# A change to a kernel

A Trainium2 kernel in raw Bass. Each change is traced through the code before it is run; then its result is given, and at the end why.

## The inputs

From the reference program:

~~~python
kernel_name = 'mk_adaln_ffn_d2_seqx_r4_22ac69'
~~~

The reference program's inputs, by name, type and shape:

~~~text
x: float32 [8, 256, 512]
cond_2048: float32 [8, 512]
L0_cond_W_emb: float32 [512, 1024]
L0_cond_b_emb: float32 [1024]
L0_cond_g_norm: float32 [512]
L0_cond_W_qkv: float32 [512, 1536]
L0_cond_g_q: float32 [32]
L0_cond_g_k: float32 [32]
L0_cond_W_out: float32 [512, 512]
L0_ffn_w_up_q: int32 [2048, 512]
L0_ffn_w_up_scale: float32 [2048, 8]
L0_ffn_b_up: float32 [2048]
L0_ffn_w_up_lora_a: float32 [512, 16]
L0_ffn_w_up_lora_b: float32 [16, 2048]
L0_ffn_w_down_q: int32 [512, 2048]
L0_ffn_w_down_scale: float32 [512, 32]
L0_ffn_b_down: float32 [512]
L0_ffn_w_down_lora_a: float32 [2048, 16]
L0_ffn_w_down_lora_b: float32 [16, 512]
L1_cond_coupling: float32 [512, 512]
L1_cond_bias: float32 [512]
L1_ffn_Wr: float32 [512, 8]
L1_ffn_Wg: float32 [8, 512, 352]
L1_ffn_Wu: float32 [8, 512, 352]
L1_ffn_Wd: float32 [8, 352, 512]
L1_ffn_Sg: float32 [512, 1408]
L1_ffn_Su: float32 [512, 1408]
L1_ffn_Sd: float32 [1408, 512]
L1_ffn_Wsg: float32 [512, 1]
~~~

## The kernel

This version passes the check below. Parts that the changes do not touch are left out, as marked.

~~~python
import math
import concourse.bass as bass
from concourse import mybir
from contextlib import ExitStack
F32, F16, BF16, I32 = mybir.dt.float32, mybir.dt.float16, mybir.dt.bfloat16, mybir.dt.int32
ALU = mybir.AluOpType
ACT = mybir.ActivationFunctionType
AX = mybir.AxisListType
P = 128
E1, F1, FS = 8, 352, 1408
LANES = P // E1
TE = F1 // LANES
# ... lines 13 to 15 left out
B, T, N = 8, 256, 512
NC = N // P
HEADS, DH = 16, 32
HPC = P // DH
# ... lines 20 to 23 left out
PIECE = 1024
PIECES = 2 * NC * H0 // PIECE
DT, EPSILON, ALPHA, BETA, CLAMP = 0.01, 0.08, 0.7, 0.8, 20.0
def scan_parts(carry):
# ... lines 28 to 36 left out
    part("chi", NC, N, dtype=F16)
    part("clo", NC, N, dtype=F16)
# ... lines 39 to 47 left out
    part("ident", P)
    part("zeros", 512, dtype=BF16)
    return parts
def layer0(nc, dram, xs, wk, w_qkv, w_split, carry):
    ctx = ExitStack()
    with ctx:
        sb = lambda n, s, d=F32: ctx.enter_context(nc.sbuf_tensor(n, s, d))
        sem = lambda n: ctx.enter_context(nc.semaphore(n))
        w_emb = sb("w_emb", [P, NC, 2 * N])
        early = w_emb[:].rearrange("p c n -> p (c n)")
        qk = early[:, 0:2 * NC * T].rearrange("p (c a t) -> p c a t", a=2, t=T)
        pr = early[:, 2048:4096].rearrange("p (u a t) -> p u a t", u=HPC, a=2)
        w_out = sb("w_out", [P, NC, N])
        w_up = sb("w_up", [P, NC, 2, H0], F16)
        w_dn = sb("w_dn", [P, HC, 2, N], F16)
        hid = sb("hid", [P, HC, 2, T], F16)
        parts_mem = sb("parts_mem", [P, 6 * N])
# ... lines 65 to 70 left out
        Z = scan_parts(carry)
        kp = Z["kp"]
        coefs = linear_terms()
        sq = xn = work[:, 0:1024].rearrange("p (c t) -> p c t", c=NC)
# ... lines 75 to 77 left out
        prT = work[:, 1024:3072].rearrange("p (u a t) -> p u a t", u=HPC, a=2)
        v = work[:, 3072:4096].rearrange("p (a n) -> p a n", a=2)
        vecs = sb("vecs", [P, 64])
        condT = vecs[:, 0:NC * B].rearrange("p (c b) -> p c b", b=B)
        b_emb, g_norm = vecs[:, 32:40], vecs[:, 40:44]
        b_up, b_dn, b_scan, g_q, g_k = vecs[:, 44:60], sb("b_dn", [P, NC]), sb("b_scan", [P, NC]), vecs[:, 60:61], vecs[:, 61:62]
        eps = vecs[:, 62:63]
        ones = sb("ones", [P, P])
        headones = sb("headones", [P, P])
        ident = sb("ident", [P, P])
        ss = sb("ss", [P, 2 * NC, B])
        amp = sb("amp", [P, NC, B])
        bias2 = sb("bias2", [P, NC])
        rs = sb("rs", [P, 2, T])
        nmax = sb("nmax", [P, HPC, 2])
# ... lines 93 to 96 left out
        kd = [fs[:, 23:24], fs[:, 24:25]]
        psum_e = sb("psum_e", [P, HEADS, 2])
        rinv = sb("rinv", [P, HEADS, 2])
        late = sb("late", [P, N + H0 + NC * T])
        x1s = late[:, 0:NC * T].bitcast(F16).rearrange("p (c h t) -> p c h t", c=NC, h=2)
        oT = late[:, N + H0:].rearrange("p (c t) -> p c t", c=NC)
        lora_up, lora_dn = late[0:R, 0:N + H0], late[32:32 + R, 0:N + H0]
        part_in = [parts_mem[:, a * N:(a + 1) * N] for a in range(3)] + [late[:, 1152:1152 + N], late[:, 1664:1664 + N]]
        part_out = [parts_mem[:, (3 + a) * N:(4 + a) * N].bitcast(F16).rearrange("p (h n) -> p h n", h=2) for a in range(3)]
        third = late[:, 2176:2176 + N // 2].bitcast(F16)
        largest = late[:, NC * T:NC * T + 3 * TILES]
        bank = [ctx.enter_context(nc.psum_tensor(f"l0bank{i}", [P, 512], F32)) for i in range(8)]
        X, Ob, D = bank[0:4], bank[4:6], bank[6:8]
        G, Rb = X[0:2], X[2:4]
# ... lines 111 to 118 stand in the diff
        S = {n: sem("l0_" + n) for n in names}
        block = ctx.enter_context(nc.Block())
        xv = xs[:, 0:NC * B * T].rearrange("p (c b t) -> p c b t", c=NC, b=B)
        codes_in = [S["codes0"], S["codes1"], S["codes2"]]
        part_loaded, part_stored = [S[f"part_in{a}"] for a in range(5)], [S[f"part_out{a}"] for a in range(3)]
        PARTS, DEPTH = 3 * TILES, 5
        SLOTS = NC + HEADS
        def spread(first, count, at, early, stop):
            if at < NC:
                lo, hi = at * early, (at + 1) * early
            else:
                rest = count - NC * early
                lo, hi = (NC * early + rest * (at - NC + k) // HEADS for k in (0, 1))
            return [n for n in range(first + lo, first + hi) if n < stop]
# ... lines 133 to 140 left out
        def split_piece(h):
            if h < PIECES // 2:
                cols = slice(h % 2 * PIECE, h % 2 * PIECE + PIECE)
                return lambda low: w_up[:, h // 2, low, cols], scales[h % 3]
            hc = 2 * (h - PIECES // 2)
            return lambda low: w_dn[:, hc:hc + 2, low, :], scales[h % 3].rearrange("p (a n) -> p a n", a=2)
        @block.sync
        def _(sp):
# ... lines 149 to 151 left out
            sp.dma_start(w_emb[:], dram["w_emb"]).then_inc(S["emb_in"], 16)
# ... lines 153 to 156 left out
            for h in range(PIECES):
# ... lines 158 to 160 left out
                if h < PIECES // 2:
# ... lines 162 to 166 left out
                else:
                    hc = 2 * (h - PIECES // 2)
                    sp.dma_start(codes[u], dram["dn_q"][:, hc:hc + 2, :].rearrange("p a n -> p (a n)")).then_inc(codes_in[u], 16)
                    for a in range(2):
                        for half in range(2):
                            sp.dma_start(scales[u][half * 64:half * 64 + 64, a * N:(a + 1) * N],
# ... lines 173 to 177 left out
            def load_part(n):
# ... lines 179 to 181 left out
                sp.dma_start(part_in[n % DEPTH], dram["w_tiles"][tile, :, a * N:(a + 1) * N]).then_inc(part_loaded[n % DEPTH], 16)
            def store_part(n):
                tile, a = n // 3, n % 3
                sp.wait_ge(S["part_done"], PARTS + n + 1)
                sp.dma_start(w_split[tile, :, a * 2 * N:(a + 1) * 2 * N], part_out[a].rearrange("p h n -> p (h n)")).then_inc(part_stored[a], 16)
            def store_third(tile):
                sp.wait_ge(S["part_third"], tile + 1)
                sp.dma_start(w_split[tile, :, 6 * N:7 * N], third).then_inc(S["third_out"], 16)
            sp.wait_ge(S["split"], PIECES)
# ... lines 191 to 200 left out
            sp.dma_start(w_qkv[:, :, 0:N], dram["coupling"]).then_inc(S["coupling_in"], 16)
            sp.wait_ge(S["d_x1"], B)
# ... lines 203 to 208 left out
        def _(pl):
            pl.memset(ones[:], 1.0).then_inc(S["gch"], 1)
            pl.memset(ident[:], 0.0).then_inc(S["gch"], 1)
            pl.memset(headones[:], 1.0).then_inc(S["gch"], 1)
            pl.memset(eps, 1e-6).then_inc(S["gch"], 1)
            pl.wait_ge(S["gch"], 4)
            pl.affine_select(out=ident[:], in_=ident[:], compare_op=ALU.not_equal, fill=1.0, base=0,
                             pattern=[[-1, P]], channel_multiplier=1).then_inc(S["gch"], 1)
            hv = headones[:].rearrange("p (h d) -> p h d", d=DH)
            pl.affine_select(out=hv, in_=hv, compare_op=ALU.is_ge, fill=0.0, base=0,
                             pattern=[[-DH, HPC], [0, DH]], channel_multiplier=1).then_inc(S["gch"], 1)
            pl.wait_ge(S["gch"], 6)
            pl.affine_select(out=hv, in_=hv, compare_op=ALU.is_ge, fill=0.0, base=DH - 1,
                             pattern=[[DH, HPC], [0, DH]], channel_multiplier=-1).then_inc(S["eye"], 1)
            pl.wait_ge(S["d_bounds"], 1)
            pl.partition_all_reduce(fs[:, 0:7], fs[:, 0:7], P, bass.bass_isa.ReduceOp.max).then_inc(S["g_bounds"], 1)
            for h in range(PIECES):
                half, full = split_piece(h)
                pl.wait_ge(S["a_whi"], h + 1)
# ... lines 228 to 233 left out
            def batch(b):
                if b == 1:
                    pl.wait_ge(S["xs_in"], 16)
                pl.wait_ge(S["d_xn"], b + 1)
                for c in range(NC):
                    slot = xv[:, c, b, :]
                    ins = pl.tensor_scalar(slot, slot, bias2[:, c:c + 1], None, ALU.add)
# ... lines 241 to 245 left out
                pl.wait_ge(S["d_span"], b + 1)
                pl.partition_all_reduce(span, span, P, bass.bass_isa.ReduceOp.max).then_inc(S["g_span"], 1)
# ... lines 248 to 251 left out
            def link(ins):
                steps[0] += 1
                ins.then_inc(S["gmax"], 1)
                pl.wait_ge(S["gmax"], steps[0])
            link(pl.partition_all_reduce(wk[:, 2:3], wk[:, 2:3], P, bass.bass_isa.ReduceOp.max))
            link(pl.tensor_scalar(wk[:, 2:3], wk[:, 2:3], 2.0 ** -100, None, ALU.max))
            ki = wk[:].bitcast(I32)
            link(pl.tensor_scalar(ki[:, 2:3], ki[:, 2:3], 2.0 ** -23, None, ALU.mult))
            link(pl.tensor_scalar(ki[:, 0:1], ki[:, 2:3], -2.0 ** 23, float((254 + 13) << 23), ALU.mult, ALU.add))
            link(pl.tensor_scalar(ki[:, 1:2], ki[:, 2:3], 2.0 ** 23, float((13 + Q_BITS) << 23), ALU.mult, ALU.subtract))
# ... lines 262 to 264 left out
            pl.wait_ge(S["d_x1"], B)
# ... lines 266 to 278 left out
            pl.memset(xs[:, NC * B * T:], 0.0)
            pl.memset(Z["ident"], 0.0).then_inc(S["coef"], 1)
            pl.wait_ge(S["coef"], 1)
            pl.affine_select(out=Z["ident"], in_=Z["ident"], compare_op=ALU.not_equal, fill=1.0, base=0,
# ... lines 283 to 287 left out
        def _(act):
            act.dma_start(xv[:, :, 0, :], dram["x"][:, :, 0, :]).then_inc(S["x_in"], 16)
            nc.scalar.preload_act_table_set("natural_log_exp_and_others")
            def squares(b):
                act.activation(sq[:], xv[:, :, b, :], ACT.Square).then_inc(S["a_sqx"], 1)
# ... lines 293 to 298 left out
            def relu(n, j):
                act.wait_ge(S["p_up"], n * RELUS + j + 1)
                for i in range(2):
                    half = D[j % 2][:, i * T:(i + 1) * T]
                    ins = act.activation(half, half, ACT.Relu, bias=bsc[:, 2 * j + i:2 * j + i + 1])
                ins.then_inc(S["a_relu"], 1)
                act.wait_ge(S["a_relu"], n * RELUS + j + 1)
                act.activation(hid[:, 2 * j:2 * j + 2, 0, :], D[j % 2][:].rearrange("p (a t) -> p a t", a=2), ACT.Copy).then_inc(S["a_up"], 1)
            def weights_high(h):
                half, full = split_piece(h)
                act.wait_ge(S["stage"], h + 1)
                act.activation(half(0), full, ACT.Copy).then_inc(S["a_whi"], 1)
            def high(n):
                if n == 0:
                    act.wait_ge(S["wscale"], 1)
                tile, a, load = n // 3, n % 3, PARTS + n
                act.wait_ge(part_loaded[load % DEPTH], 16 * (load // DEPTH + 1))
                if tile:
                    act.wait_ge(part_stored[a], 16 * tile)
                    if a == 2:
                        act.wait_ge(S["part_third"], tile)
# ... lines 320 to 326 stand in the diff
                ffn = b > 0
                def relus(parts):
                    for part in parts:
                        if ffn and part < HC and part % 2:
                            relu(b - 1, part // 2)
                def highs(at):
                    for n in split_parts(b, at):
                        high(n)
                def square(c):
                    act.wait_ge(S["p_qk"], b * NC + c + 1)
                    act.activation(sqh[:, c % 2], G[c % 2][:].rearrange("p (a t) -> p a t", a=2), ACT.Square).then_inc(S["a_sq"], 1)
                def values():
                    for i in range(2):
                        act.wait_ge(S["p_v"], b * 2 + i + 1)
                        act.activation(v[:, i, :], Ob[i][:], ACT.Copy).then_inc(S["a_v"], 1)
                if ffn:
                    act.wait_ge(S["d_scale"], b)
                    act.activation(x1s[:, :, 0, :], x1, ACT.Identity, scale=r_).then_inc(S["a_x1"], 1)
                    values()
                square(0)
                for c in range(NC):
# ... lines 348 to 350 left out
                    if ffn and c == 0:
                        act.wait_ge(S["d_x1"], b)
                    act.activation(rh[:, c % 2], Rb[c % 2][:].rearrange("p (a t) -> p a t", a=2), ACT.Ln, scale=1.0 / DH, bias=eps).then_inc(S["achain"], 1)
                    act.wait_ge(S["achain"], b * 5 + 2 + c)
                    act.activation(rh[:, c % 2], rh[:, c % 2], ACT.Exp, scale=-0.5).then_inc(S["a_hr"], 1)
                    if not ffn and c:
                        weights_high(c - 1)
                    relus(ffn_qk[c])
                    highs(c)
                if not ffn:
                    values()
                    weights_high(NC - 1)
                def exps(h):
                    act.wait_ge(S["d_max"], b * HEADS + h + 1)
                    for qc in range(2):
# ... lines 366 to 396 stand in the diff
            act.wait_ge(S["d_scale"], B)
            act.activation(x1s[:, :, 0, :], x1, ACT.Identity, scale=r_).then_inc(S["a_x1"], 1)
            for j in range(RELUS):
                relu(B - 1, j)
            nc.scalar.preload_act_table_set("exp_and_others")
        @block.tensor
        def _(pe):
            mm = nc.tensor.matmul
# ... lines 405 to 411 stand in the diff
            pe.wait_ge(S["emb_in"], 16)
            pe.wait_ge(S["vec_in"], 48)
            for m in range(2 * NC):
                for k in range(NC):
                    ins = mm(Ob[1][:, m * B:(m + 1) * B], w_emb[:, k, m * P:(m + 1) * P], condT[:, k, :], start=(k == 0), stop=(k == NC - 1))
            ins.then_inc(S["mm_ss"], 1)
            pe.wait_ge(S["qkv_in"], 16)
            pe.wait_ge(S["amps"], 1)
            def lora(h):
                if h == 0:
                    pe.wait_ge(S["lora_ok"], 1)
                else:
                    pe.wait_ge(S["stage"], h)
                for i in range(2):
                    if h < PIECES // 2:
                        c, col = h // 2, N + h % 2 * PIECE + i * 512
                        a, bb = lora_up[:, c * P:(c + 1) * P], lora_up[:, col:col + 512]
                    else:
                        hc = 2 * (h - PIECES // 2) + i
                        a, bb = lora_dn[:, hc * P:(hc + 1) * P], lora_dn[:, H0:H0 + N]
                    ins = mm(D[i][:], a, bb, start=True, stop=True)
                ins.then_inc(S["mm_lora"], 1)
            def ffn_part(n, part):
                if part < HC:
                    j = part // 2
                    if part in (0, 2):
                        pe.wait_ge(S["d_x2"], 2 * n + 1 + part // 2)
                    if part == 0:
                        pe.wait_ge(S["d_x1"], n + 1)
                    if part % 2 == 0 and j >= 2:
                        pe.wait_ge(S["d_up"], n * RELUS + j - 1)
                    for k in range(NC):
                        for w, q in ((0, 0), (0, 1), (1, 0)):
                            ins = mm(D[j % 2][:, (part % 2) * T:(part % 2 + 1) * T], w_up[:, k, w, part * P:(part + 1) * P], x1s[:, k, q, :],
# ... lines 446 to 448 left out
                else:
                    m, quarter = (part - HC) // 4, (part - HC) % 4
                    if part == HC:
                        pe.wait_ge(S["d_up"], n * RELUS + RELUS - 1)
                    if part == HC + 3:
                        pe.wait_ge(S["d_up"], n * RELUS + RELUS)
                    for k in range(4 * quarter, 4 * quarter + 4):
                        for w, q in ((0, 0), (0, 1), (1, 0)):
                            ins = mm(D[m // 2][:, (m % 2) * T:(m % 2 + 1) * T], w_dn[:, k, w, m * P:(m + 1) * P], hid[:, k, q, :],
# ... lines 458 to 460 left out
            def batch(b, ffn, more):
                pe.wait_ge(S["d_xn"], b + 1)
                def values(after):
                    for i in range(2):
                        for k in range(NC):
                            ins = mm(Ob[i][:], xn[:, k, i * P:(i + 1) * P], w_qkv[:, k, 2 * N:3 * N], start=(k == 0), stop=(k == NC - 1))
# ... lines 467 to 469 left out
                def head_norm(c):
                    pe.wait_ge(S["a_sq"], b * NC + c + 1)
                    if c >= 2:
                        pe.wait_ge(S["a_hr"], b * NC + c - 1)
                    mm(Rb[c % 2][:], headones[:], sqh[:, c % 2].rearrange("p a t -> p (a t)"), start=True, stop=True).then_inc(S["p_hr"], 1)
                if ffn:
                    values(lambda: None)
                for c in range(NC):
                    if c >= 2:
                        pe.wait_ge(S["d_qk"], b * NC + c - 1)
                    for a in range(2):
                        for k in range(NC):
                            ins = mm(G[c % 2][:, a * T:(a + 1) * T], w_qkv[:, k, a * N + c * P:a * N + (c + 1) * P], xn[:, k, :],
# ... lines 483 to 486 left out
                    if not ffn:
                        lora(c)
                    if ffn and c < NC - 1:
                        for part in ffn_qk[c]:
                            ffn_part(b - 1, part)
                if ffn:
                    ffn_part(b - 1, ffn_qk[-1][0])
                    head_norm(NC - 1)
                    for part in ffn_qk[-1][1:]:
                        ffn_part(b - 1, part)
                else:
                    values(lambda: head_norm(NC - 1))
                def scores(c):
                    if c == 0:
                        pe.wait_ge(S["d_qk"], b * NC + NC)
                    else:
                        pe.wait_ge(S["d_pt"], b * HEADS + HPC * c)
                    for qc in range(2):
                        for j in range(HPC):
                            r = DH * j
# ... lines 507 to 513 stand in the diff
                    ins.then_inc(S["p_t"], 1)
                def weighted(c):
# ... lines 516 to 523 stand in the diff
                            ins = mm(Ob[c % 2][DH * j:DH * (j + 1), 0:T], v[:, kc, n:n + DH], prT[:, j, kc, :], start=(kc == 0), stop=(kc == 1))
                    ins.then_inc(S["p_pv"], 1)
                for c in range(NC):
# ... lines 527 to 534 stand in the diff
                    for j in range(HPC):
                        if not ffn and HPC * c + j + NC < PIECES:
                            lora(HPC * c + j + NC)
# ... lines 538 to 543 stand in the diff
                        ffn_part(b - 1, part)
# ... lines 545 to 551 stand in the diff
                    if m % 2:
                        ins.then_inc(S["p_wo"], 1)
            batch(0, False, True)
            with pe.Fori(1, B - 1) as b:
                batch(b, True, True)
            batch(B - 1, True, False)
            for part in range(2 * HC):
                ffn_part(B - 1, part)
        @block.vector
        def _(dve):
            count = [0]
            def link(ins):
                count[0] += 1
                ins.then_inc(S["chain"], 1)
                dve.wait_ge(S["chain"], count[0])
            dve.sem_inc(S["d_x2"], 2)
            dve.wait_ge(S["vec_in"], 48)
            dve.tensor_reduce(fs[:, 6:7], b_up, AX.X, ALU.max, apply_absolute_value=True)
            dve.wait_ge(S["bounds_in"], 16)
            for i, (lo, hi) in enumerate(((0, 1), (1, 2), (2, 2.5), (2.5, 4.5), (4.5, 6.5), (6.5, 7))):
                ins = dve.tensor_reduce(fs[:, i:i + 1], bounds[:, int(lo * P):int(hi * P)], AX.X, ALU.max, apply_absolute_value=True)
            ins.then_inc(S["d_bounds"], 1)
            dve.wait_ge(S["mm_ss"], 1)
            link(dve.tensor_tensor(ss[:], Ob[1][:, 0:2 * NC * B].rearrange("p (m b) -> p m b", b=B), b_emb.unsqueeze(2).to_broadcast([P, 2 * NC, B]), ALU.add))
            link(dve.scalar_tensor_tensor(amp[:], ss[:, 0:NC, :], 1.0, g_norm.unsqueeze(2).to_broadcast([P, NC, B]), ALU.add, ALU.mult))
            link(dve.tensor_scalar(bias2[:], b_scan[:], ALPHA / BETA, None, ALU.subtract))
            link(dve.tensor_tensor(bias2[:], bias2[:], b_dn[:], ALU.add))
            dve.scalar_tensor_tensor(g_q, g_q, DH ** -0.5, g_k, ALU.mult, ALU.mult).then_inc(S["amps"], 1)
            def weight_scales():
                dve.wait_ge(S["g_bounds"], 1)
                ki = fs[:].bitcast(I32)
                pairs = fs[:, 2:6].rearrange("p (a b) -> p a b", b=2)
                link(dve.tensor_tensor(fs[:, 7:9], pairs[:, :, 0], pairs[:, :, 1], ALU.mult))
                link(dve.tensor_scalar(fs[:, 7:9], fs[:, 7:9], float(R), None, ALU.mult))
                link(dve.scalar_tensor_tensor(fs[:, 9:11], fs[:, 0:2], 7.5, fs[:, 7:9], ALU.mult, ALU.add))
                link(dve.tensor_scalar(fs[:, 9:11], fs[:, 9:11], 2.0 ** -60, None, ALU.max))
                link(dve.tensor_scalar(ki[:, 11:13], ki[:, 9:11], 0x7F800000, None, ALU.bitwise_and))
                link(dve.reciprocal(fs[:, 13:15], fs[:, 11:13]))
                link(dve.tensor_scalar(swu, fs[:, 13:14], 2.0, None, ALU.mult))
                link(dve.tensor_scalar(swd, fs[:, 14:15], 2.0 ** 13, None, ALU.mult))
                link(dve.tensor_tensor(kw, fs[:, 11:12], fs[:, 12:13], ALU.mult))
                link(dve.tensor_scalar(kw, kw, 2.0 ** -14, None, ALU.mult))
                link(dve.tensor_tensor(floor, fs[:, 6:7], swu, ALU.mult))
                link(dve.tensor_scalar(floor, floor, 2.0 ** -11, None, ALU.mult))
                link(dve.tensor_scalar(b_up, b_up, swu, None, ALU.mult))
                dve.wait_ge(S["lora"], 32)
                dve.tensor_scalar(lora_up[:, 0:N], lora_up[:, 0:N], swu[0:R, :], None, ALU.mult)
                dve.tensor_scalar(lora_dn[:, 0:H0], lora_dn[:, 0:H0], swd[32:32 + R, :], None, ALU.mult).then_inc(S["lora_ok"], 1)
            def restore(h):
                u = h % 3
                dmas = [3 if n < PIECES // 2 else 5 for n in range(PIECES)]
# ... lines 603 to 606 left out
                for i in range(2):
                    half = scales[u][:, i * 512:(i + 1) * 512]
                    ins = dve.scalar_tensor_tensor(half, half, swu if h < PIECES // 2 else swd, D[i][:], ALU.mult, ALU.add)
# ... lines 610 to 625 left out
            def second(n, i):
# ... lines 627 to 630 left out
                dve.scalar_tensor_tensor(slots, D[i][:].rearrange("p (a t) -> p a t", a=2), kd[n % 2], slots, ALU.mult, ALU.add).then_inc(S["d_x2"], 1)
            def hidden_low(n, j):
                dve.wait_ge(S["a_up"], n * RELUS + j + 1)
                h = hid[:, 2 * j:2 * j + 2]
                dve.tensor_tensor(h[:, :, 1, :], D[j % 2][:].rearrange("p (a t) -> p a t", a=2), h[:, :, 0, :], ALU.subtract).then_inc(S["d_up"], 1)
            def normed_input(b):
                if b == 1:
                    dve.wait_ge(S["xs_in"], 16)
                dve.wait_ge(S["a_rstd"], b + 1)
                link(dve.tensor_tensor(xn[:], xv[:, :, b, :], rs[:, 1:2, :].to_broadcast([P, NC, T]), ALU.mult))
                for c in range(NC):
                    ins = dve.tensor_scalar(xn[:, c, :], xn[:, c, :], amp[:, c, b:b + 1], ss[:, NC + c, b:b + 1], ALU.mult, ALU.add)
                ins.then_inc(S["d_xn"], 1)
            def scale(b):
                dve.wait_ge(S["g_span"], b + 1)
                ki = fs[:].bitcast(I32)
                link(dve.tensor_scalar(peak, span, floor, 2.0 ** -60, ALU.max, ALU.max))
                link(dve.tensor_scalar(ki[:, 21:22], ki[:, 20:21], 0x7F800000, None, ALU.bitwise_and))
                link(dve.reciprocal(r_, pw))
                dve.tensor_scalar(kd[b % 2], pw, kw, None, ALU.mult)
                dve.tensor_scalar(bsc[:], b_up, r_, None, ALU.mult).then_inc(S["d_scale"], 1)
            def low(b):
                dve.wait_ge(S["a_x1"], b + 1)
                dve.scalar_tensor_tensor(x1s[:, :, 1, :], x1, r_, x1s[:, :, 0, :], ALU.mult, ALU.subtract).then_inc(S["d_x1"], 1)
            def batch(b):
                ffn = b > 0
                if ffn:
                    low(b - 1)
                for c in range(NC):
                    dve.wait_ge(S["a_hr"], b * NC + c + 1)
                    dve.scalar_tensor_tensor(qk[:, c, 0, :], G[c % 2][:, 0:T], g_q, rh[:, c % 2, 0, :], ALU.mult, ALU.mult)
                    dve.tensor_tensor(qk[:, c, 1, :], G[c % 2][:, T:2 * T], rh[:, c % 2, 1, :], ALU.mult).then_inc(S["d_qk"], 1)
                    if not ffn:
                        restore(c)
                    lows(b, ffn_qk[c])
                    parts(b, c)
                def row_max(h):
# ... lines 668 to 680 stand in the diff
                    dve.wait_ge(S["p_t"], b * HEADS + h + 1)
                    dve.tensor_copy(prT[:, h % HPC].rearrange("p a t -> p (a t)"), X[h % HPC][:]).then_inc(S["d_pt"], 1)
                    parts(b, NC + h)
                for c in range(NC):
# ... lines 685 to 711 stand in the diff
                if ffn:
                    second(b - 1, 1)
                scale(b)
            def lows(b, group):
                for part in group:
                    if b and part < HC and part % 2:
                        hidden_low(b - 1, part // 2)
            normed_input(0)
            weight_scales()
            for b in range(B):
                batch(b)
            low(B - 1)
            coupling = w_qkv[:, :, 0:N]
            dve.wait_ge(S["coupling_in"], 16)
            setup = [0]
            last_low = [0]
            def due(count):
                for _ in range(count):
# ... lines 730 to 736 left out
            dve.wait_ge(S["d_x1"], B)
# ... lines 738 to 743 left out
            tie(dve.reciprocal(kp[:, 3:4], kp[:, 2:3]))
# ... lines 745 to 763 left out
            tie(dve.tensor_scalar(Z["unshift"], b_scan[:], -1.0, ALPHA / BETA, ALU.mult, ALU.add))
# ... lines 765 to 770 left out
            tie(dve.reciprocal(wk[:, 7:8], wk[:, 6:7]), False)
# ... lines 772 to 777 left out
NG = T // G
GT = G * B
W = NC * B
# ... lines 781 to 793 left out
def layer1(nc, dram, xs, wk, w_split, carry, out):
    ctx = ExitStack()
    with ctx:
        sb = lambda n, s, d=F32: ctx.enter_context(nc.sbuf_tensor(n, s, d))
        sem = lambda n: ctx.enter_context(nc.semaphore(n))
        Z = scan_parts(carry)
        chi, clo, kp, unshift, qraw, pst = (Z[n] for n in ("chi", "clo", "kp", "unshift", "qraw", "pst"))
        cq, cp, c2, c3, c4, cd = (Z[n] for n in ("cq", "cp", "c2", "c3", "c4", "cd"))
        lanes, ident, zeros = Z["lanes"], Z["ident"], Z["zeros"]
# ... lines 803 to 813 left out
        wd = sb("wd", [P, 2, 3, N], F16)
# ... lines 815 to 821 left out
        pscan = ctx.enter_context(nc.psum_tensor("pscan", [P, 4, 256], F32))
        sq, cub = pscan[:, 3, 0:W], pscan[:, 3, W:2 * W]
# ... lines 824 to 836 left out
        S = {n: sem("l1_" + n) for n in names}
# ... lines 838 to 840 left out
        xv = xs[:, 0:NC * B * T].rearrange("p (c b t) -> p c b t", c=NC, b=B)
        def drive(t):
            return xs[:, bass.ds(t, NC * B * T)].rearrange("p (c b t) -> p c b t", c=NC, b=B)[:, :, :, 0]
# ... lines 844 to 865 left out
        def _(sp):
            sp.dma_start(wr[:], dram["w_router"]).then_inc(S["vin"], 16)
            def load_up(tile, slot, done):
                sp.wait_ge(S["up_done"], done)
                sp.sem_inc(S["spseq"], 1)
                sp.dma_start(wgu[:, slot].rearrange("p a h c f -> p (a h c f)"),
                             w_split[bass.ds(tile, 1), :, 0:4 * N].rearrange("o p n -> (o p) n")).then_inc(wsem[slot], 16)
            def load_down(tile, slot, done):
                sp.wait_ge(S["dn_done"], done)
                sp.sem_inc(S["spseq"], 1)
                sp.dma_start(wd[:, slot].rearrange("p h n -> p (h n)"),
                             w_split[bass.ds(tile, 1), :, 4 * N:7 * N].rearrange("o p n -> (o p) n")).then_inc(dsem[slot], 16)
# ... lines 878 to 905 left out
        def _(pl):
            rows = lambda ap, n: ap.unsqueeze(1).to_broadcast([P, n, W])
# ... lines 908 to 914 left out
            def step(seg, i, u, t, scan, tile, old):
# ... lines 916 to 919 left out
                pl.tensor_tensor(A[u][:, 0:4, :], A[u][:, 0:4, :], rows(md[:], 4), ALU.add).then_inc(S["lin_ready"], 1)
# ... lines 921 to 925 left out
                pl.tensor_tensor(A[u][:, 1:5, :], A[u][:, 1:5, :], mq[:], ALU.add).then_inc(S["e_ready"], 1)
# ... lines 927 to 931 left out
                pl.tensor_tensor(A[u][:, 2:5, :], A[u][:, 2:5, :], ms[:], ALU.add).then_inc(S["e_ready"], 1)
# ... lines 933 to 938 left out
                pl.tensor_tensor(A[u][:, 3:5, :], A[u][:, 3:5, :], ms3[:], ALU.add).then_inc(S["e_ready"], 1)
# ... lines 940 to 944 left out
                pl.tensor_tensor(ms4[:], ms4[:], A[u][:, 4, :], ALU.add).then_inc(S["pchain"], 1)
# ... lines 946 to 955 left out
        def _(act):
# ... lines 957 to 962 left out
            def step(seg, i, u, t, scan, tile, old):
                for s in range(4):
                    if scan:
# ... lines 966 to 968 left out
                        act.activation(th[:, :, 0, :], v3(src[:]), ACT.Tanh, scale=unit).then_inc(S["th_ready"], 1)
                        act.activation(t32, src[:], ACT.Tanh, scale=unit).then_inc(S["t32_ready"], 1)
                        if s == 0:
                            act.wait_ge(S["clip_ready"], t + 1)
                        act.activation(sq, state[s][:], ACT.Square, scale=unit).then_inc(S["sq_ready"], 1)
                    first = tile and isinstance(i, int) and i == 0
                    if s == 0 and (scan or (first and u == 0)):
                        if not scan:
                            act.wait_ge(S["clip_ready"], T + 1)
# ... lines 978 to 981 left out
                    if tile:
                        at = (i, u, s) if isinstance(i, int) else None
                        if at == (0, 0, 0):
                            act.wait_ge(S["traced"], seg * G + G + 1)
                            act.activation(qg[:].rearrange("p c (t b) -> p c t b", b=B), tokens, ACT.Identity, scale=kp[:, 7:8]).then_inc(S["copied"], 1)
                        elif at == (0, 0, 1):
                            act.wait_ge(S["up_done"], seg * TILES + 2)
                            act.activation(qh[:, 0].rearrange("p c (t b) -> p c t b", b=B), tokens, ACT.Identity, scale=kp[:, 10:11]).then_inc(S["q_high"], 1)
# ... lines 990 to 995 left out
                        if at == (0, 1, 0):
                            act.wait_ge(S["rt_max"], seg + 1)
                            for c in range(2):
                                act.activation(ex[:, c, 0:E1], rt[:, c, 0:E1], ACT.Exp, bias=neg[:, c:c + 1], accum_out=es[:, c, 0:1])
                                ins = act.activation(ex[:, c, E1:E1 + 1], rt[:, c, E1:E1 + 1], ACT.Exp, scale=-1.0)
# ... lines 1001 to 1008 left out
            def silu(n):
                act.wait_ge(S["gate_done"], n + 1)
                act.activation(sg[:], pg[:, 0:GT], ACT.Tanh, scale=half).then_inc(S["sg_ready"], 1)
            def hidden_high(seg, j, slot):
# ... lines 1013 to 1015 left out
                act.activation(hg[:, slot, 0, :], hp[:], ACT.Identity, scale=2.0 ** -11).then_inc(S["hi_ready"], 1)
            def moved(seg, c):
                act.wait_ge(S["dn_done"], seg * TILES + TILES + 2)
                act.wait_ge(S["stored"], 16 * seg + 16)
                act.activation(oo[:, c], pd[c // 2][:, (c % 2) * GT:(c % 2 + 1) * GT].rearrange("p (t b) -> p t b", b=B), ACT.Identity,
                               scale=wk[:, 5:6], bias=unshift[:, c:c + 1]).then_inc(S["moved"], 1)
# ... lines 1022 to 1029 left out
        def _(pe):
            mm = nc.tensor.matmul
            pe.sem_inc(S["up_done"], 2)
            pe.sem_inc(S["dn_done"], 2)
            def split_product(dst, slot, a, ks):
                for k in ks:
                    for w, q in ((0, 0), (0, 1), (1, 0)):
                        ins = mm(dst[:, 0:GT], wgu[:, slot, a, w, k, :], qh[:, q, k, :],
# ... lines 1038 to 1053 left out
            def down(slot, seg, j, dloads, ms_):
# ... lines 1055 to 1057 left out
                for m in ms_:
                    for w, h in ((0, 0), (1, 0), (2, 1)):
                        ins = mm(pd[m // 2][:, (m % 2) * GT:(m % 2 + 1) * GT], wd[:, slot, w, m * P:(m + 1) * P], hg[:, slot, h, :],
# ... lines 1061 to 1068 left out
            def step(seg, i, u, t, scan, tile, old):
# ... lines 1070 to 1091 left out
                for s in range(4):
                    if scan:
                        pe.wait_ge(S["th_ready"], t * 4 + s + 1)
                        for m in range(NC):
                            for k in range(NC):
                                mm(pscan[:, 0, m * B:(m + 1) * B], clo[:, k, m * P:(m + 1) * P], th[:, k, 0, :], start=(m == 0 and k == 0), stop=False, skip_group_check=True)
                        pe.wait_ge(S["tl_ready"], t * 4 + s + 1)
                        for m in range(NC):
                            for k in range(NC):
                                ins = mm(pscan[:, 0:2, m * B:(m + 1) * B], chi[:, k, m * P:(m + 1) * P], th[:, k],
# ... lines 1102 to 1105 left out
            def route(seg, c):
# ... lines 1107 to 1109 left out
                for k in range(NC):
                    ins = mm(pr_[:, 16 * c:16 * c + E1 + 1], qg[:, k, c * P:(c + 1) * P], wr[:, k, :], start=(k == 0), stop=(k == NC - 1))
                if c:
                    ins.then_inc(S["rt_mm"], 1)
            def spread_gates(seg):
                pe.wait_ge(S["rt_wide"], seg + 1)
                for r in range(2):
                    for c in range(2):
                        ins = nc.tensor.transpose(pr_[:, r * GT + c * P:r * GT + (c + 1) * P], wide[:, c, r, :], ident[:])
                ins.then_inc(S["rt_tr"], 1)
            def clear(seg, old):
                if old:
                    pe.wait_ge(S["moved"], seg * NC)
                for i in range(2):
                    mm(pd[i][:], zeros[:, 0:P], zeros[:], start=True, stop=False, skip_group_check=True)
# ... lines 1125 to 1133 left out
        def _(dve):
# ... lines 1135 to 1142 left out
            def step(seg, i, u, t, scan, tile, old):
# ... lines 1144 to 1153 left out
                for s in range(4):
# ... lines 1155 to 1189 left out
                    if scan:
# ... lines 1191 to 1195 left out
                        chain(dve.scalar_tensor_tensor(cub, sq, shift, state[s][:], ALU.add, ALU.mult), False)
# ... lines 1197 to 1203 left out
                        chain(dve.scalar_tensor_tensor(pscan[:, 2, 0:W], cub, -RK[s - 1] / 3, A[u][:, s, :], ALU.mult, ALU.add), False)
# ... lines 1205 to 1208 left out
                        dve.tensor_reduce(nxt[:], pscan[:, 0:3, 0:W].rearrange("p a w -> p w a"), AX.X, ALU.add).then_inc(S["q_ready"], 1)
# ... lines 1210 to 1214 left out
            def act_gate(n, at_once=False):
# ... lines 1216 to 1218 left out
                dve.scalar_tensor_tensor(ha[:], sg[:], 1.0, pg[:, 0:GT], ALU.add, ALU.mult).then_inc(S["ha_ready"], 1)
# ... lines 1220 to 1232 left out
            def hidden_low(seg, j, slot):
                n = seg * TILES + j
                dve.wait_ge(S["hi_ready"], n + 2)
                dve.scalar_tensor_tensor(hg[:, slot, 1, :], hg[:, slot, 0, :], -2.0 ** 11, hp[:], ALU.mult, ALU.add).then_inc(S["hid_ready"], 1)
# ... lines 1237 to 1241 left out
            def sums(seg, c):
                dve.wait_ge(S["moved"], seg * NC + c + 1)
                dve.tensor_tensor(oo[:, c], oo[:, c], xv[:, c, :, bass.ds(seg * G, G)].rearrange("p b t -> p t b"), ALU.add).then_inc(S["out_ready"], 1)
            RL = 10
            def route(seg):
# ... lines 1247 to 1263 left out
                def chosen():
# ... lines 1265 to 1269 left out
                    for c in range(2):
                        ins = dve.scalar_tensor_tensor(msk[:, c, 1, :], lanes[:], topf[:, c, 1:2], msk[:, c, 0, :], ALU.is_equal, ALU.add)
                    chain(ins)
                def weights():
                    dve.wait_ge(S["rt_exp"], seg + 1)
                    chain(dve.tensor_scalar(es[:, :, 1:2], es[:, :, 0:1], 2.0, None, ALU.mult), False)
                    chain(dve.tensor_scalar(es[:, :, 2:3], ex[:, :, E1:E1 + 1], 1.0, 2.0, ALU.add, ALU.mult))
                    chain(dve.reciprocal(es[:, :, 1:3], es[:, :, 1:3]))
# ... lines 1278 to 1280 left out
                def widened():
                    for c in range(2):
                        dve.tensor_copy(wide[:, c, 0, :].rearrange("p (e r) -> p e r", r=LANES), msk[:, c, 0, :].unsqueeze(2).to_broadcast([P, E1, LANES]))
                        ins = dve.tensor_copy(wide[:, c, 1, :], es[:, c, 2:3].to_broadcast([P, P]))
                    ins.then_inc(S["rt_wide"], 1)
# ... lines 1286 to 1290 left out
                return [largest, chosen, weights, widened, spread]
# ... lines 1292 to 1302 left out
def build(nc, dram, out):
    w_split = nc.dram_tensor("w_split", (TILES, P, 7 * N), F16, kind="Internal").ap()
    with nc.sbuf_tensor("xs", [P, NC * B * T + T], F32) as xs, nc.sbuf_tensor("wk", [P, 8], F32) as wk, \
            nc.sbuf_tensor("carry", [P, 4 * NC * T], F32) as carry, nc.sbuf_tensor("w_qkv", [P, NC, 3 * N], F32) as w_qkv:
        layer0(nc, dram, xs, wk, w_qkv, w_split, carry)
        layer1(nc, dram, xs, wk, w_split, carry, out)
def arranged(inputs, np):
# ... lines 1310 to 1312 left out
    up_q, dn_q = g("L0_ffn_w_up_q").T, g("L0_ffn_w_down_q").T
    a = {
        "x": np.ascontiguousarray(part(g("x").transpose(2, 0, 1))),
        "w_emb": part(g("L0_cond_W_emb")), "w_qkv": part(g("L0_cond_W_qkv")), "w_out": part(g("L0_cond_W_out")),
        "up_q": part(up_q), "dn_q": part(dn_q), "up_s": g("L0_ffn_w_up_scale").T, "dn_s": g("L0_ffn_w_down_scale").T,
        "lora": np.stack([np.concatenate([g("L0_ffn_w_up_lora_a").T, g("L0_ffn_w_up_lora_b")], 1),
                          np.concatenate([g("L0_ffn_w_down_lora_a").T, g("L0_ffn_w_down_lora_b")], 1)]),
        "vecs": np.concatenate([part(g("cond_2048").T).reshape(P, NC * B), part(g("L0_cond_b_emb")), part(g("L0_cond_g_norm")),
                                part(g("L0_ffn_b_up")), np.tile(g("L0_cond_g_q"), HPC)[:, None], np.tile(g("L0_cond_g_k"), HPC)[:, None]], 1),
        "b_dn": part(g("L0_ffn_b_down")), "b_scan": part(g("L1_cond_bias")),
    }
    def columns(e, s):
        mixed = g(e).reshape(E1, N, TE, LANES).transpose(2, 1, 0, 3).reshape(TE, NC, P, P)
        shared = g(s).reshape(NC, P, TS, P).transpose(2, 0, 1, 3)
        return np.concatenate([mixed, shared], 0).transpose(0, 2, 1, 3).reshape(TILES, P, N)
    down = np.concatenate([g("L1_ffn_Wd").reshape(E1, TE, LANES, N).transpose(1, 0, 2, 3).reshape(TE, P, N), g("L1_ffn_Sd").reshape(TS, P, N)], 0)
# ... lines 1329 to 1332 left out
    a["coupling"] = part(g("L1_cond_coupling").T)
    a["cond"] = part(g("cond_2048").T).reshape(P, W)
    a["w_router"] = part(np.concatenate([g("L1_ffn_Wr"), g("L1_ffn_Wsg")], 1))
    return {k: np.ascontiguousarray(v) for k, v in a.items()}
def kernel(**inputs):
# ... lines 1338 to 1346 left out
    out = nc.dram_tensor("out", (P, NC, T, B), _mybir.dt.float32, kind="ExternalOutput").ap()
# ... lines 1348 to 1350 left out
~~~

## The check

Each version is built for the chip and then run in the instruction-level simulator with its race detector on. The run must end, and the outputs must be finite and agree with the reference within bounds. A version can fail by a data race, a semaphore race, a deadlock, NaN or inf, wrong values, a read of memory that it has not written, or a refusal by the build. The simulator fills memory that was never written with NaN and refuses most reads of bytes that still belong to an earlier tile.

## Change 1, to the kernel above

~~~diff
--- before.py
+++ after.py
@@ -111,8 +111,8 @@
         names = ("x_in xs_in emb_in qkv_in wo_in lora vec_in bounds_in coupling_in codes0 codes1 codes2 "
                  "eye gch mm_ss amps "
                  "p_nrm p_qk p_hr p_v p_s p_t p_pv p_wo p_up p_dn x_biased "
-                 "a_sqx a_rstd a_sq a_hr a_v a_exp a_oT a_relu a_up a_x1 a_whi "
-                 "d_xn d_qk d_max d_rinv d_pn d_pt d_sum d_span g_span d_scale d_x1 d_up d_x2 "
+                 "a_sqx a_rstd a_sq a_hr a_v a_exp a_wide a_relu a_up a_x1 a_whi "
+                 "d_xn d_qk d_max d_rinv d_pt d_oT d_sum d_span g_span d_scale d_x1 d_up d_x2 "
                  "chain achain seq plseq "
                  "mm_lora scaled stage split d_bounds g_bounds lora_ok "
                  "part_in0 part_in1 part_in2 part_in3 part_in4 part_out0 part_out1 part_out2 part_hi part_done part_third third_out widest gmax wscale state_in mx par coef setup").split()
@@ -320,7 +320,7 @@
                 act.activation(part_out[a][:, 0, :], part_in[load % DEPTH], ACT.Identity, scale=wk[:, 0:1]).then_inc(S["part_hi"], 1)
             def norm(b):
                 act.wait_ge(S["p_nrm"], b + 1)
-                act.activation(rs[:, 0, :], Ob[0][:, T:2 * T], ACT.Ln, scale=1.0 / N, bias=eps).then_inc(S["achain"], 1)
+                act.activation(rs[:, 0, :], Ob[1][:, T:2 * T], ACT.Ln, scale=1.0 / N, bias=eps).then_inc(S["achain"], 1)
                 act.wait_ge(S["achain"], b * 5 + 1)
                 act.activation(rs[:, 1, :], rs[:, 0, :], ACT.Exp, scale=-0.5).then_inc(S["a_rstd"], 1)
             def batch(b):
@@ -366,31 +366,33 @@
                         ins = act.activation(pr[:, h % HPC, qc, :], X[h % HPC][:, qc * T:(qc + 1) * T], ACT.Exp,
                                              bias=nmax[:, h % HPC, qc:qc + 1], accum_out=psum_e[:, h, qc:qc + 1])
                     ins.then_inc(S["a_exp"], 1)
-                    if not ffn and 3 <= h and h + 1 < PIECES:
-                        weights_high(h + 1)
                     highs(NC + h)
-                def gathered(c):
+                def pieces(h, count):
+                    for piece in range(h + NC, min(h + NC + count, PIECES)):
+                        if not ffn:
+                            weights_high(piece)
+                def widened(c):
                     act.wait_ge(S["p_pv"], b * NC + c + 1)
-                    if c == 2 and b + 1 < B:
-                        act.wait_ge(S["p_nrm"], b + 2)
-                    act.activation(oT[:, c, :], Ob[c % 2][:, 0:T], ACT.Copy).then_inc(S["a_oT"], 1)
+                    act.activation(oT[:, c, :], Ob[c % 2][:, T:2 * T], ACT.Copy).then_inc(S["a_wide"], 1)
                 for c in range(NC):
                     exps(HPC * c)
                     exps(HPC * c + 1)
                     if c:
-                        gathered(c - 1)
-                    if c == NC - 1 and b + 1 < B:
-                        norm(b + 1)
+                        widened(c - 1)
                     relus(ffn_quad[c][0:2])
                     exps(HPC * c + 2)
+                    pieces(HPC * c, 1)
                     relus(ffn_quad[c][2:3])
                     exps(HPC * c + 3)
+                    pieces(HPC * c + 1, HPC - 1)
                     relus(ffn_quad[c][3:])
-                    if c == NC - 2 and b + 1 < B:
+                    if c == 0 and b + 1 < B:
                         if b == 0:
                             act.wait_ge(S["xs_in"], 16)
                         squares(b + 1)
-                gathered(NC - 1)
+                    if c == 1 and b + 1 < B:
+                        norm(b + 1)
+                widened(NC - 1)
             norm(0)
             for b in range(B):
                 batch(b)
@@ -405,7 +407,7 @@
             def norm_sum(b):
                 pe.wait_ge(S["a_sqx"], b + 1)
                 for k in range(NC):
-                    ins = mm(Ob[0][:, T:2 * T], ones[:], sq[:, k, :], start=(k == 0), stop=(k == NC - 1))
+                    ins = mm(Ob[1][:, T:2 * T], ones[:], sq[:, k, :], start=(k == 0), stop=(k == NC - 1))
                 ins.then_inc(S["p_nrm"], 1)
             pe.wait_ge(S["eye"], 1)
             norm_sum(0)
@@ -507,7 +509,7 @@
                             ins = mm(X[j][:, qc * T:(qc + 1) * T], qk[r:r + DH, c, 0, qc * P:(qc + 1) * P], qk[r:r + DH, c, 1, :], start=True, stop=True)
                     ins.then_inc(S["p_s"], 1)
                 def transposed(h):
-                    pe.wait_ge(S["d_pn"], b * HEADS + h + 1)
+                    pe.wait_ge(S["a_exp"], b * HEADS + h + 1)
                     for kc in range(2):
                         for qc in range(2):
                             ins = nc.tensor.transpose(X[h % HPC][:, kc * T + qc * P:kc * T + (qc + 1) * P], pr[:, h % HPC, qc, kc * P:(kc + 1) * P], ident[:])
@@ -516,8 +518,15 @@
                     pe.wait_ge(S["d_pt"], b * HEADS + HPC * (c + 1))
                     if c == 0:
                         pe.wait_ge(S["a_v"], b * 2 + 2)
+                    if c == 1 and more:
+                        pe.wait_ge(S["a_rstd"], b + 2)
                     if c >= 2:
-                        pe.wait_ge(S["a_oT"], b * NC + c - 1)
+                        pe.wait_ge(S["d_oT"], b * NC + c - 1)
+                    pe.wait_ge(S["d_rinv"], b * NC + c + 1)
+                    for qc in range(2):
+                        for j in range(HPC):
+                            mm(Ob[c % 2][DH * j:DH * (j + 1), T + qc * P:T + (qc + 1) * P], rinv[:, HPC * c + j, qc:qc + 1].to_broadcast([P, DH]), ident[:],
+                               start=True, stop=True)
                     for kc in range(2):
                         for j in range(HPC):
                             n = (HPC * c + j) * DH
@@ -527,8 +536,6 @@
                     scores(c)
                     if c:
                         weighted(c - 1)
-                    if c == NC - 1 and more:
-                        norm_sum(b + 1)
                     for part in ffn_quad[c][0:2]:
                         if ffn:
                             ffn_part(b - 1, part)
@@ -538,6 +545,8 @@
                         transposed(HPC * c + j)
                         if ffn:
                             ffn_part(b - 1, ffn_quad[c][2 + j])
+                        if (c, j) == (1, 1) and more:
+                            norm_sum(b + 1)
                 weighted(NC - 1)
                 if ffn:
                     for part in ffn_last:
@@ -545,7 +554,7 @@
                 else:
                     pe.wait_ge(S["split"], PIECES)
                     pe.wait_ge(S["wo_in"], 16)
-                pe.wait_ge(S["a_oT"], b * NC + NC)
+                pe.wait_ge(S["d_oT"], b * NC + NC)
                 for m in range(NC):
                     for k in range(NC):
                         ins = mm(Rb[m // 2][:, (m % 2) * T:(m % 2 + 1) * T], w_out[:, k, m * P:(m + 1) * P], oT[:, k, :], start=(k == 0), stop=(k == NC - 1))
@@ -668,13 +677,12 @@
                     if h % HPC == 0:
                         dve.wait_ge(S["p_s"], b * NC + h // HPC + 1)
                     dve.tensor_reduce(nmax[:, h % HPC, :], X[h % HPC][:].rearrange("p (a t) -> p a t", a=2), AX.X, ALU.max, negate=True).then_inc(S["d_max"], 1)
-                def normed(h):
-                    dve.wait_ge(S["a_exp"], b * HEADS + h + 1)
-                    dve.reciprocal(rinv[:, h, :], psum_e[:, h, :]).then_inc(S["d_rinv"], 1)
-                    dve.wait_ge(S["d_rinv"], b * HEADS + h + 1)
-                    for qc in range(2):
-                        ins = dve.tensor_scalar(pr[:, h % HPC, qc, :], pr[:, h % HPC, qc, :], rinv[:, h, qc:qc + 1], None, ALU.mult)
-                    ins.then_inc(S["d_pn"], 1)
+                def inverse(c):
+                    dve.wait_ge(S["a_exp"], b * HEADS + HPC * (c + 1))
+                    dve.reciprocal(rinv[:, HPC * c:HPC * (c + 1), :], psum_e[:, HPC * c:HPC * (c + 1), :]).then_inc(S["d_rinv"], 1)
+                def gathered(c):
+                    dve.wait_ge(S["a_wide"], b * NC + c + 1)
+                    dve.tensor_tensor(oT[:, c, :], Ob[c % 2][:, 0:T], oT[:, c, :], ALU.mult).then_inc(S["d_oT"], 1)
                 def turned(h):
                     if not ffn and h + NC < PIECES:
                         restore(h + NC)
@@ -685,27 +693,27 @@
                     h = HPC * c
                     row_max(h)
                     row_max(h + 1)
-                    normed(h)
                     row_max(h + 2)
-                    normed(h + 1)
+                    if c:
+                        gathered(c - 1)
                     turned(h)
                     lows(b, ffn_quad[c][0:2])
                     row_max(h + 3)
-                    normed(h + 2)
                     turned(h + 1)
                     lows(b, ffn_quad[c][2:3])
-                    normed(h + 3)
                     turned(h + 2)
-                    if c == NC - 1 and b + 1 < B:
-                        normed_input(b + 1)
+                    inverse(c)
                     turned(h + 3)
                     lows(b, ffn_quad[c][3:])
+                    if c == 2 and b + 1 < B:
+                        normed_input(b + 1)
                     if ffn and c == NC - 1:
                         second(b - 1, 0)
+                gathered(NC - 1)
                 for i in range(2):
                     dve.wait_ge(S["p_wo"], b * 2 + i + 1)
                     if i == 0:
-                        dve.wait_ge(S["a_oT"], b * NC + NC)
+                        dve.wait_ge(S["d_oT"], b * NC + NC)
                     dve.tensor_tensor(x1[:, 2 * i:2 * i + 2, :].rearrange("p a t -> p (a t)"), Rb[i][:], oT[:, 2 * i:2 * i + 2, :].rearrange("p a t -> p (a t)"), ALU.add).then_inc(S["d_sum"], 1)
                 dve.wait_ge(S["d_sum"], 2 * b + 2)
                 dve.tensor_reduce(span, x1, AX.XY, ALU.max, apply_absolute_value=True).then_inc(S["d_span"], 1)
~~~

### Trace

1. Hunks in order.
- Semaphore names: `a_oT` and `d_pn` go, `a_wide` and `d_oT` come; the total is unchanged.
- ACT `norm`: reads `Ob[1][:, T:2*T]` in place of `Ob[0]`.
- ACT batch: `weights_high` moves to `pieces`, `widened` copies `Ob[c % 2][:, T:2*T]` into `oT`, `squares(b+1)` moves to the end of c=0, `norm(b+1)` to the end of c=1.
- PE: `norm_sum` targets `Ob[1]`, runs at (c,j)==(1,1). `transposed` waits on `a_exp`. `weighted` gains waits and eight matmuls that spread `rinv`. The output projection waits on `d_oT`.
- DVE: `normed` becomes `inverse(c)`, `gathered(c)` multiplies PSUM by `oT`, `normed_input(b+1)` moves to c=2.

2. Algebra. `pr` now holds exp without division, at most 1. `prT[:, j, kc, :]` has k on partitions and q on columns, so the PV product is [d, q] on rows 32j..32j+31. The new matmul has stationary `rinv[:, h, qc:qc+1].to_broadcast([P, DH])`, [128, 32], and moving `ident`, so out[m, n] = rinv[n]. It lands in columns T+qc*128+n, which is query qc*128+n. `gathered` multiplies columns 0:T by this. Division after the sum gives the same value.

3. Operand legality. The output is 32 partitions starting at 32j, 128 fp32 columns, one bank; the PV matmul already uses that column position. `gathered` has one PSUM input and one SBUF input, as VectorE requires. A stationary operand with step 0 is an ordinary free-dim step; the Trainium skill's PSUM and TensorE pages forbid nothing here, though they do not name step 0 for fp32 weights. A small doubt remains.

4. Accumulation bits. Does a `start=True` clear a live group? By the PSUM page the clear covers the bank on the written quadrants. In `weighted`, the eight spreading matmuls each finish alone, before PV kc=0 starts. PV kc=0 for j clears quadrant j only, once; kc=1 adds to columns 0:T, whose bits are set. The spread data stays, since only bits are cleared. `norm_sum` runs its four k matmuls together, with nothing else open in `Ob[1]`.

5. `Ob[1]` over time. `values` fills it, and ACT copies it out. `weighted(0)` waits `a_v >= b*2+2` at the start of c=1, before `norm_sum(b+1)` at (1,1). ACT reads it after `p_nrm`. `weighted(1)` waits `a_rstd >= b+2`, raised after the Ln. For the last batch `more` is False and no norm exists. This bank is free of a collision.

6. `Ob` reuse. For b=0: `weighted(2)` waits `d_oT >= 1`, the gather of c=0; `weighted(3)` waits 2. `widened(c)` waits `p_pv`, and `gathered(c)` waits `a_wide`, so ACT and DVE do not read one bank together. Next batch `values` overwrites both only after PE passed `d_oT >= b*NC+NC`. Batch 7 ends at 32, matching four increments per batch.

7. `rinv`. `inverse(c)` waits `a_exp >= 16b+4(c+1)`, so all four sums exist; `d_rinv` now rises once per c, and PE waits b*4+c+1. Both sides were changed. The next batch's rewrite follows `row_max`, itself behind PE's later work.

8. `pr` and `nmax`. `exps(h+4)` rewrites `pr[h%4]` after `d_max`, after `p_s`, whose scores waited `d_pt >= 16b+4c`; `transposed(h)` is finished by then. `X[h%4]` is overwritten by the transpose after `a_exp`, hence after `row_max(h)` too.

9. `sq` is `xn`. Does `squares(b+1)` at c=0 overwrite `xn` too early? It follows `exps(3)`, which follows `p_s` of c=0; PE issued all QK and value matmuls before that, and matmuls complete in order. `normed_input(b+1)` waits `a_rstd`, which follows `p_nrm`, so `norm_sum` has read `sq`. `prT` and `v` occupy columns 1024 onward. Other aliases of the area are in lines left out.

10. `oT`. DVE's addition for x1 waits `d_oT` and precedes `row_max` of the next batch; PE's `w_out` reads precede its next scores. So `widened(0)` of the next batch is ordered behind both. `achain` still gives five per batch: norm(b+1) is entered with 5(b+1) and waits 5(b+1)+1.

11. Queue trace, batch 0. PIECES is 16. ACT at c=0: exps 0,1,2, piece 4, exps 3, pieces 5,6,7. Piece 4 needs `restore(4)` in `turned(0)`, which follows `row_max(2)` and needs `lora(4)` at j=0. Piece 7 needs `restore(7)` in `turned(3)`, after `inverse(0)`; that needs `exps(3)`, already issued before pieces 5 to 7. At c=2, pieces 12 to 15; at c=3 `min` gives none. Every piece from 4 on is covered once, 0 to 3 in the QK phase.

12. Queue trace, middle batch. DVE c=1: row_max 4,5,6, `gathered(0)`, which needs `widened(0)` after `exps(5)`: met. PE c=1: `weighted(0)`, then transposes 4 and 5, then `norm_sum`, needing `squares` from the end of ACT's c=0; its relus need only PE parts of c=0. ACT's norm at the end of c=1 needs `p_nrm` and parts of c=1; PE then passes `a_rstd` at c=2. DVE meets `normed_input` at c=2 end. No cycle shows. At c=3 `second` and the last gather still remain.

13. The wait `act.wait_ge(S["xs_in"], 16)` in batch 0 now stands at the end of c=0 instead of c=2. Could the load sit behind the piece loop on SP? At that point ACT has issued the high halves only up to piece 7. If the three staging slots are released only by finished pieces, a load issued after SP's last piece could never come and ACT would stop. The issuing line is left out, among lines 153 to 156 or 174 to 177. With the old place, ACT had done piece 12, so both placements would have worked. This is the one open hang risk; no printed line shows it.

14. GpSimd's in-place bias on `xv` for b+1 waits `d_xn >= b+2`, which now comes earlier, but its queue still passes `d_span` of batch b first. `squares` and `normed_input` read that slot before `d_xn` rises.

15. Weighing. Values, banks, bits and counters close. The riskiest new access is the norm sum sharing `Ob[1]` with the spread reciprocals, closed by `pe.wait_ge(S["a_rstd"], b + 2)`. The unseen place of the `xs` load leaves a possible deadlock, ranked first among the ways to fail. The forecast is a pass.

Verdict before the run: it passes the check (chance of passing: 72 in 100).

### Result

The version failed with a data race.

~~~text
PsumBankConflict: PSUM bank conflict (core 0): Activation READ(l0bank5) and the earlier PE WRITE(l0bank5) both use PSUM bank 5, partitions 0-31, and nothing orders them: the earlier instruction is PE instruction #15 and engine Activation is only synchronized with PE instructions through #4.
Prior Instruction I-2498 :  PE Matmult out=[dt.float32@l0bank5_set+16:[[512, 128], [1, 8]]] in=[dt.float32@vecs_set+16:[[64, 128], [1, 8]], dt.float32@w_emb_set+2304:[[4096, 128], [1, 128]]] start_tensor_calc=False stop_tensor_calc=False tile_size=(128, 128) tile_position=(0, 0) 
Current Instruction I-1064 : ACT Activation wait:S[l0_p_nrm]>=1 out=[dt.float32@rs_set:[[512, 128], [1, 256]]] in=[dt.float32@l0bank5_set+256:[[512, 128], [1, 256]], dt.float32@vecs_set+62:[[64, 128], [1, 1]], 0.001953125, 0] func=ActivationFunctionType.Ln  update:S[l0_achain]++1
~~~

## Trying a fix

The message pairs two users of bank 5, `Ob[1]`. The earlier PE write is a matmul from `w_emb` and `vecs` into columns 16 to 23, the `m == 2` group of the embedding product. The current ACT instruction is the `Ln` of `norm(0)`, reading columns 256 to 511 after `p_nrm >= 1`. PE raises `p_nrm` in `norm_sum(0)` and only then issues the embedding matmuls, so that wait cannot order them. Moving `norm` and `norm_sum` to `Ob[1]` set this off; disjoint columns do not prevent a bank conflict. The DVE read of the embedding result has no order against the `Ln` either. A repair must separate both uses: moving product and DVE read to `Ob[0]`, now free in the prologue, restores the old separation and needs no new wait.

~~~diff
--- before.py
+++ after.py
@@ -416,5 +416,5 @@
             for m in range(2 * NC):
                 for k in range(NC):
-                    ins = mm(Ob[1][:, m * B:(m + 1) * B], w_emb[:, k, m * P:(m + 1) * P], condT[:, k, :], start=(k == 0), stop=(k == NC - 1))
+                    ins = mm(Ob[0][:, m * B:(m + 1) * B], w_emb[:, k, m * P:(m + 1) * P], condT[:, k, :], start=(k == 0), stop=(k == NC - 1))
             ins.then_inc(S["mm_ss"], 1)
             pe.wait_ge(S["qkv_in"], 16)
@@ -582,5 +582,5 @@
             ins.then_inc(S["d_bounds"], 1)
             dve.wait_ge(S["mm_ss"], 1)
-            link(dve.tensor_tensor(ss[:], Ob[1][:, 0:2 * NC * B].rearrange("p (m b) -> p m b", b=B), b_emb.unsqueeze(2).to_broadcast([P, 2 * NC, B]), ALU.add))
+            link(dve.tensor_tensor(ss[:], Ob[0][:, 0:2 * NC * B].rearrange("p (m b) -> p m b", b=B), b_emb.unsqueeze(2).to_broadcast([P, 2 * NC, B]), ALU.add))
             link(dve.scalar_tensor_tensor(amp[:], ss[:, 0:NC, :], 1.0, g_norm.unsqueeze(2).to_broadcast([P, NC, B]), ALU.add, ALU.mult))
             link(dve.tensor_scalar(bias2[:], b_scan[:], ALPHA / BETA, None, ALU.subtract))
~~~

The embedding product and its DVE read now use `Ob[0]`, while `norm(0)` uses `Ob[1]`. The first `values` writes both banks only after `d_xn >= 1`, which follows the DVE read and `a_rstd`. No semaphore count or space total changes. The later norms are guarded by `a_v` and `a_rstd`. What remains is a fault this early stop hid: the likely risk is the `xs_in` wait placed earlier, or an alias in left-out lines. Chance of passing: 80 in 100.

The patched version passed the check.

The run confirms that with the embedding product and its DVE read in `Ob[0]` the check finds no conflict and no later fault. It does not show behaviour on a chip, where the patched version was not run. The patch cures the fault: the embedding product and its DVE read no longer share a bank with the `Ln` of `norm(0)`. PE's norm sum and that `Ln` still share `Ob[1]`, and `p_nrm` orders them. It adds no wait and keeps every part of the change. The forecast's worry over `xs_in` did not come true.

## Why change 1 failed

The rule that decides the case, given by the message and by the Trainium skill's PSUM page, is that accesses by two engines to one bank and quadrant must be ordered, whatever the columns. Before the change no wait protected these lines either. The norm sum was in `Ob[0]` and the embedding product in `Ob[1]`, so separate banks did.

A chip can be harmed: the same page measured overlapping TensorE writes and ScalarE reads as `PSUM_COLLISION` with wrong data read. Whether these two would overlap in time was not run.

The trace in hindsight. Step 5 went wrong. It opened the bank's history with "`values` fills it" and concluded "This bank is free of a collision". The prologue was never visited, though `norm(0)` and `norm_sum(0)` use the edited lines too. The printed embedding loop directly after `norm_sum(0)`, with waits on `emb_in` and `vec_in` only, was there to be found.

Step 4's "with nothing else open in `Ob[1]`" holds for accumulation groups. It is no test of access by other engines, such as ACT's `Ln` or DVE's read after `mm_ss`. Step 15's "Values, banks, bits and counters close" repeats the error for the banks, and its wait on `a_rstd` covers only the later sharing in `weighted(1)`, not the prologue.

Step 13's possible deadlock over `xs_in` was ranked first in step 15. The patched version keeps that wait where the change put it, and it ran to the end, so that fault is absent there.

To carry over. When a change moves a PSUM result to another bank, list every use of the new bank by every engine, prologue and one-time setup included, and find the wait, or the chain of waits, that orders each pair of accesses by different engines to one bank and quadrant, even where the columns are disjoint.
